# A change to a kernel

A Trainium2 kernel in raw Bass for eight cores. Each change is traced through the code before it is run; then its result is given, and at the end why.

## The inputs

From the reference program:

~~~python
kernel_name = 'mk_conv_preact_d2_conv_nchw384_r4_d43596'
_drawn_inputs = setup_inputs
def setup_inputs(seed: int=0):
    np.random.seed(seed)
    _w = jnp.asarray
    def _rec_inputs():
        import jax
        import jax.numpy as jnp
        _gk = jax.random.key(seed)
        x = -0.0001538 + 1 * jax.random.normal(jax.random.fold_in(_gk, 1), (16, 96, 32, 32), jnp.float32)
        return x
    x = _rec_inputs()
    def _L0_conv_setup():
        import jax, jax.numpy as jnp
        import numpy as np
        B, C, H, W = (16, 96, 32, 32)
        NUM_HEADS = 8
        HEAD_DIM = C // NUM_HEADS
        SCALE = HEAD_DIM ** (-0.5)
        key = jax.random.key(seed)
        k0, k1, k2, k3 = jax.random.split(key, 4)
        s = 0.02
        return {'x': jax.random.normal(k0, (B, C, H, W), dtype=jnp.float32), 'w_qkv': jax.random.normal(k1, (3 * C, C), dtype=jnp.float32) * s, 'w_proj': jax.random.normal(k2, (C, C), dtype=jnp.float32) * s, 'b_proj': jax.random.normal(k3, (C,), dtype=jnp.float32) * s}
    _L0_conv_all = _L0_conv_setup()
    _L0_conv_in = {k: v for k, v in _L0_conv_all.items() if k in ('w_qkv', 'w_proj', 'b_proj')}
    del _L0_conv_all
    def _L1_conv_setup():
        import jax, jax.numpy as jnp
        import numpy as np
        B, C, H, W = (32, 96, 28, 28)
        E, HID, K = (4, 96, 2)
        key = jax.random.key(seed)
        ks = jax.random.split(key, 5)
        x = jax.random.normal(ks[0], (B, C, H, W), jnp.float32)
        gate_w = jax.random.normal(ks[1], (C, E), jnp.float32) * 0.02
        gate_b = jnp.zeros((E,), jnp.float32)
        w1 = jax.random.normal(ks[2], (E, HID, C), jnp.float32) * 0.02
        b1 = jnp.zeros((E, HID), jnp.float32)
        w2 = jax.random.normal(ks[3], (E, C, HID), jnp.float32) * 0.02
        b2 = jnp.zeros((E, C), jnp.float32)
        return {'x': x, 'gate_w': gate_w, 'gate_b': gate_b, 'w1': w1, 'b1': b1, 'w2': w2, 'b2': b2}
    _L1_conv_all = _L1_conv_setup()
    _L1_conv_in = {k: v for k, v in _L1_conv_all.items() if k in ('gate_w', 'gate_b', 'w1', 'b1', 'w2', 'b2')}
    del _L1_conv_all
    return {'x': x, 'L0_conv_w_qkv': _L0_conv_in['w_qkv'], 'L0_conv_w_proj': _L0_conv_in['w_proj'], 'L0_conv_b_proj': _L0_conv_in['b_proj'], 'L1_conv_gate_w': _L1_conv_in['gate_w'], 'L1_conv_gate_b': _L1_conv_in['gate_b'], 'L1_conv_w1': _L1_conv_in['w1'], 'L1_conv_b1': _L1_conv_in['b1'], 'L1_conv_w2': _L1_conv_in['w2'], 'L1_conv_b2': _L1_conv_in['b2']}
def setup_inputs(seed=0):
    import zlib
    import numpy as np
    out = dict(_drawn_inputs(seed))
    spreads = {'L1_conv_gate_b': (0.0, 0.8), 'L1_conv_b1': (0.0, 0.324), 'L1_conv_b2': (0.0, 0.1)}
    factors = {'L0_conv_w_qkv': 8.0,
     'L0_conv_w_proj': 8.0,
     'L0_conv_b_proj': 3.049,
     'L1_conv_gate_w': 8.0}
    for name, (base, spread) in spreads.items():
        noise = np.random.default_rng([zlib.crc32(name.encode()), seed]).standard_normal(out[name].shape)
        drawn = base * np.exp(spread * noise) if base else spread * noise
        out[name] = jnp.asarray(drawn.astype(out[name].dtype))
    for name, factor in factors.items():
        out[name] = (out[name] * factor).astype(out[name].dtype)
    return out
~~~

## The kernel

This version passes the check below. Parts that the changes do not touch are left out, as marked.

~~~python
import struct
from contextlib import ExitStack
import concourse.bass as bass
from concourse import mybir
ALU = mybir.AluOpType
ACT = mybir.ActivationFunctionType
AX = mybir.AxisListType
F32 = mybir.dt.float32
BF16 = mybir.dt.bfloat16
I32 = mybir.dt.int32
CORES = 8
B, C, H, W = 16, 96, 32, 32
OWN = B // CORES
OTHERS = B - OWN
PASSES = OTHERS // OWN
N = H * W
NH, D = 8, 12
HG = 4
UNITS = NH // HG
GROUP = D * HG
SCALE = float(D) ** -0.5
P = 128
HALF = 512
HALVES = N // HALF
KT = N // P
QT = HALF // P
PARTS = 3
# ... lines 28 to 30 left out
VW = 32
LW = VW // UNITS
DW = NH * HALF // P
E, HID, K = 4, 96, 2
BLK = E * HID // P
# ... lines 36 to 40 left out
DURING_SEARCH = OWN
ROUNDS = 2 * OWN
STEPS = KT * UNITS * HALVES
ALL = OWN * STEPS
UNIT = KT
NUNITS = ALL // UNIT
HSTEPS = UNITS * KT
LEAD = 11
SLOTS = ALL + LEAD
SHARED = HG * QT
MAXIMA = tuple((u, 0, QT, UNIT * u) for u in range(NUNITS))
# ... lines 52 to 60 stand in the diff
def steps_end(m):
    _, _, tiles, first = MAXIMA[m]
    return first + tiles * UNIT // QT
def attended(slot):
    return slot - LEAD if slot >= LEAD else None
def searched(t):
    return SHARED + HG * (t - UNIT)
LATE = HG * (ALL - LEAD)
LATE_RING = (SC, SC + 1, SC + 2, MXB, MXB + 1, MXB + 2)
# ... lines 70 to 72 left out
    before = [n for n in range(i) if SCORE_BANKS[n] == SCORE_BANKS[i]]
# ... lines 74 to 87 left out
Y_BANKS = (MXB, MXB + 1, MXB + 2, ACC, MXB)
# ... lines 89 to 91 left out
def redo(b, what, half=None):
    return REDO * b + what if half is None else REDO * b + REDO_HALF + 6 * half + what
def misc_jobs(mixing):
    at = {}
    def put(slot, *job):
        at.setdefault(slot, []).append(job)
    for r in range(OWN):
        put(FIRST_MEANS + 2 * r, "mean", r)
# ... lines 100 to 106 stand in the diff
    put(NORM, "mean", OWN)
    put(GATE, "gate", 0)
    if mixing:
        for i, slot in enumerate(HIDDEN_SLOTS):
            put(slot, "hidden", i)
        put(TURN, "turn", 0)
    put(SLOTS, "den")
    put(SLOTS + 0.5, "inverse den")
    put(SLOTS + 1, "proj", OWN * HALVES - 1)
# ... lines 116 to 119 left out
        for half in range(HALVES):
# ... lines 121 to 124 left out
def wait(eng, sem, value):
    if value > 0:
        eng.wait_ge(sem, value)
def search_place(t, i):
    _, tile, tiles, first = MAXIMA[share(t)]
    h, r = divmod(HG * (t - first) + i, tiles * HALVES)
    return h, tile + r // HALVES, r % HALVES
def attention_mixture_kernel(nc, x, x_rest, wqk, wv, wp, gw, gb, w1, b1, w2, b2, b2_tiles, ident, gavg, spread_den,
                             one_row, expert_rows, out):
    with ExitStack() as ctx:
# ... lines 135 to 139 left out
        def sem(name):
            pass_sems.append(fixed(name))
            return pass_sems[-1]
        ps = ctx.enter_context(nc.psum_tensor("ps", [P, 8, HALF], F32))
        X = sb("X", [C, OWN, N])
        xn = sb("xn", [C, OWN, N])
        Qs = sb("Qs", [P, OWN, HALVES, UNITS, HG, HALF], BF16)
# ... lines 147 to 153 stand in the diff
        acc_sb = [sb(f"acc_sb{i}", [P, HALF]) for i in range(HALVES)]
        den = [sb(f"den{i}", [P, HALF]) for i in range(HALVES)]
        lc = [sb(f"lc{i}", [P, DW]) for i in range(HALVES)]
# ... lines 157 to 163 stand in the diff
        negm = [sb(f"negm{i}", [P, MR]) for i in range(2)]
        mts = sb("mts", [MR, P])
        mparts = sb("mparts", [MR, PARTS, P], BF16)
        identity = sb("identity", [P, P])
        gavg_sb = sb("gavg_sb", [C, C])
        wqk_sb = sb("wqk_sb", [C, 2, C])
# ... lines 170 to 180 left out
        ones = sb("ones", [P, P])
# ... lines 182 to 193 left out
        scale = sb("scale", [P, OWN, KT])
# ... lines 195 to 211 left out
        q_dram = nc.dram_tensor("q_scratch", (OWN, HALVES, PARTS, UNITS, D, HG * HALF), BF16).ap()
        k_dram = nc.dram_tensor("k_scratch", (OWN, PARTS, UNITS, D, HG * N), BF16).ap()
# ... lines 214 to 216 left out
        w_mean, w_qk, w_in = fixed("w_mean"), fixed("w_qk"), fixed("w_in")
# ... lines 218 to 223 left out
        queued, shifted = fixed("queued"), sem("shifted")
        saved, more_in, redone, stored_again = fixed("saved"), fixed("more_in"), fixed("redone"), fixed("stored_again")
        x_in = [[sem(f"x_in{b}{i}") for i in range(HALVES)] for b in range(OWN)]
        chain_v, chain_p = sem("chain_v"), sem("chain_p")
        gn_in, gn_lg, gn_sd, gn_out = sem("gn_in"), sem("gn_lg"), sem("gn_sd"), sem("gn_out")
# ... lines 229 to 238 stand in the diff
        misc_ready, misc_out = sem("misc_ready"), sem("misc_out")
        mx_ready, max_done, negm_ready = sem("mx_ready"), sem("max_done"), sem("negm_ready")
        mparts_ready = sem("mparts_ready")
        mrow_in = [sem(f"mrow_in{i}") for i in range(2)]
        st_ready, exp_done, pv_done, acc_out = sem("st_ready"), sem("exp_done"), sem("pv_done"), sem("acc_out")
        lc_in, rl_ready, r_out, l_in = sem("lc_in"), sem("rl_ready"), sem("r_out"), sem("l_in")
        den_ready, on_ready = sem("den_ready"), sem("on_ready")
        first_spread, first_spread_out = sem("first_spread"), sem("first_spread_out")
        h_xn, e_in, e_out = sem("h_xn"), sem("e_in"), sem("e_out")
        scale_ready, cnt_in = sem("scale_ready"), sem("cnt_in")
        hid_ready, hid_out = sem("hid_ready"), sem("hid_out")
# ... lines 250 to 262 stand in the diff
        block = ctx.enter_context(nc.Block())
# ... lines 264 to 279 stand in the diff
                sp.wait_ge(q_out[b][half], q_stored(b, half))
                for c in range(PARTS):
                    sp.dma_start(Qs[c * PARTS * D:(c + 1) * PARTS * D, b, half, g].rearrange("p h n -> p (h n)"),
                                 q_dram[b, half, :, g].rearrange("k d n -> d k n")).then_inc(q_in[b][half][g], 16)
            def place_max(m):
                u, tile, tiles, _ = MAXIMA[m]
                b, half, g = unit(u)
                for k in range(PARTS):
                    sp.wait_ge(mparts_ready, PARTS * m + k + 1)
                    sp.dma_start(Qs[PAIRS + k:PAIRS + k + 1, b, half, g, :, tile * P:(tile + tiles) * P],
                                 mparts[0:HG * tiles, k, :]).then_inc(mrow_in[m % 2], 16)
            def collect_den(hh):
                half = hh % HALVES
                sp.wait_ge(acc_out, hh + 1)
                sp.dma_start(lc[half][:], acc_sb[half][D:P:LW, :]).then_inc(lc_in, 16)
            def spread_den_rows(hh):
                half = hh % HALVES
                sp.wait_ge(rl_ready, hh + 1)
                sp.dma_start(r_dram[half].rearrange("h (c w) -> (h c) w", w=DW), lc[half][:]).then_inc(r_out, 16)
# ... lines 299 to 330 stand in the diff
                todo[3 * UNIT + 1] = [(load_image_parts, 1)]
                for slot in sorted(todo):
# ... lines 333 to 339 stand in the diff
                    load_q(0, half, g)
            def store_image(qk):
                sp.wait_ge(parts_ready, PARTS * (qk + 1))
                if qk == 0:
                    for half in range(HALVES):
                        store_q(1, half)
                else:
                    for k in range(PARTS):
                        store_k(1, k)
# ... lines 349 to 356 left out
            def load_image(b, src):
                for half in range(HALVES):
                    cols = slice(half * HALF, (half + 1) * HALF)
# ... lines 360 to 402 left out
        def _(pe):
            def run_pass(mixing):
                jobs, number = misc_jobs(mixing)
                def turn(*job):
                    wait(pe, misc_out, number[job])
                def mean(r):
# ... lines 409 to 411 left out
                    turn("mean", r)
                    pe.matmul(ps[0:C, MISC, 0:GRP * HALVES * 6], same[:],
                              placed[:, r].rearrange("c t k -> c (t k)"), start=True, stop=True).then_inc(misc_ready, 1)
                def keep_warm(n, bank):
                    for _ in range(n):
                        pe.matmul(ps[:, bank, :], warm[:, 0:P], warm[:, P:], start=True, stop=True)
                def project_pad(qk, half, i):
# ... lines 419 to 449 stand in the diff
                    turn("v", b, i)
                    n = KT // 2
                    for k in range(n):
                        kt = i * n + k
                        mm = pe.matmul(ps[:, MISC, k * C:(k + 1) * C], xn[:, b, kt * P:(kt + 1) * P], wv_sb[:],
                                       start=True, stop=True)
                    mm.then_inc(misc_ready, 1)
# ... lines 457 to 465 stand in the diff
                    rows = HG * MAXIMA[m][2]
                    pe.wait_ge(negm_ready, m + 1)
                    turn("max", m)
                    pe.transpose(ps[0:rows, MISC, 0:P], negm[m % 2][:, 0:rows], identity[:]).then_inc(misc_ready, 1)
                def proj(hh):
# ... lines 471 to 473 left out
                    pe.matmul(ps[0:C, MISC, :], wp_sb[:], on[hh % HALVES][:],
                              start=True, stop=True).then_inc(misc_ready, 1)
                def den_():
                    pe.wait_ge(acc_out, OWN * HALVES)
                    turn("den")
                    for q in range(QT):
                        mm = pe.matmul(ps[:, MISC, q * NH:(q + 1) * NH], acc_sb[1][:, q * P:(q + 1) * P],
                                       spread_sb[:, 0:P:LW], start=True, stop=True)
                    mm.then_inc(misc_ready, 1)
                def inverse_den():
                    pe.wait_ge(den_ready, 1)
                    turn("inverse den")
                    for q in range(QT):
                        mm = pe.matmul(ps[:, MISC, q * P:(q + 1) * P], den_rows[:, q * P:(q + 1) * P], identity[:],
                                       start=True, stop=True)
                    mm.then_inc(misc_ready, 1)
                def gate(b):
                    turn("gate", b)
                    for t in range(KT):
                        if t % QT == 0:
                            pe.wait_ge(h_xn, HALVES * b + t // QT + 1)
                        mm = pe.matmul(ps[:, MISC, t * E:(t + 1) * E], xn[:, b, t * P:(t + 1) * P], gw_sb[:],
# ... lines 496 to 541 left out
                def do_jobs(slot):
                    for job in jobs.get(slot, ()):
                        does[job[0]](*job[1:])
                def score_t(a, j):
                    m = share(a)
                    u, tile, tiles, first = MAXIMA[m]
# ... lines 548 to 558 left out
                    elif searched is not None:
                        pe.wait_ge(max_done, searched + 1)
                    for n in range(QT // tiles):
                        kt = (a - first) * (QT // tiles) + n
                        mm = pe.matmul(ps[:, bank, n * queries:(n + 1) * queries],
                                       Ks[0:ROWS, b, g, j, kt * P:(kt + 1) * P],
                                       Qs[0:ROWS, b, half, g, j, tile * P:tile * P + queries], start=True, stop=True)
                    mm.then_inc(st_ready, 1)
                def score_m(t, i):
                    u, tile, tiles, first = MAXIMA[share(t)]
                    b, half, g = unit(u)
                    h, qt, kh = search_place(t, i)
                    m = searched(t) + i
# ... lines 572 to 578 stand in the diff
                def prob_v(a, part):
                    u, tile, tiles, first = MAXIMA[share(a)]
                    b, half, g = unit(u)
                    queries = tiles * P
                    several = QT // tiles
                    todo = {1: (0,), 2: (1,), 3: (2, 3)}[part] if several == QT else (0,) if part == (2 if a < LATE // HG else 3) else ()
# ... lines 585 to 592 stand in the diff
                        pe.wait_ge(exp_done, HG * (a + 1))
                    for n in todo:
                        kt = (a - first) * several + n
                        for j in range(HG):
                            mm = pe.matmul(ps[VW * j:VW * (j + 1), ACC, tile * P:tile * P + queries],
                                           V[b][:, kt, HG * g + j, :], probs[:, a % 2, j, n * queries:(n + 1) * queries],
                                           start=a % HSTEPS == 0 and n == 0, stop=a % HSTEPS == HSTEPS - 1)
                        if n == several - 1:
                            mm.then_inc(pv_done, 1)
                for bank in PAD_BANKS:
                    keep_warm(2, bank)
                keep_warm(2, MXB)
                do_jobs(FIRST_MEANS)
                keep_warm(8, MXB)
                project_pad(0, 0, 0)
# ... lines 608 to 628 stand in the diff
                        pe.wait_ge(second_out, len(PIECES))
                    for j in range(HG):
                        if a is not None:
                            score_t(a, j)
                        if slot < ALL:
                            score_m(slot, j)
                        if a and j:
# ... lines 636 to 641 stand in the diff
                for j in range(1, HG):
                    prob_v(ALL - 1, j)
                done, spreads = 0, 0
                for slot, more, halves, idle in TAIL:
                    do_jobs(slot)
                    if mixing:
                        for n in range(done, done + more):
# ... lines 649 to 677 left out
            with pe.If(done == 0):
# ... lines 679 to 684 left out
                for b in range(OWN):
# ... lines 686 to 688 left out
                    for half in range(HALVES):
# ... lines 690 to 704 left out
                        for q in range(QT):
                            mm = pe.matmul(ps[0:C, MXB + 1, q * P:(q + 1) * P], b2_tiles_sb[:, half * QT + q], coef_t[:],
# ... lines 707 to 709 left out
        def _(act):
            def run_pass(mixing):
                jobs, number = misc_jobs(mixing)
                def left(*job):
                    act.wait_ge(misc_ready, number[job] + 1)
                def deviation(r):
                    it = slice(r, r + 1)
                    act.wait_ge(misc_out, number["mean", r] + 1)
                    nc.scalar.activation(lg[:, it], mv[:, r, 1:2], ACT.Ln, bias=eps[:]).then_inc(gn_lg, 1)
                    act.wait_ge(gn_lg, r + 1)
                    nc.scalar.activation(sc[:, it], lg[:, it], ACT.Exp, scale=-0.5).then_inc(gn_sd, 1)
                def v(b, i):
# ... lines 722 to 725 left out
                    src = ps[:, MISC, 0:n * C].rearrange("p (k h d) -> p k h d", k=n, d=D)
                    for g in range(UNITS):
                        heads = slice(HG * g, HG * (g + 1))
                        ins = nc.scalar.copy(V[b][:, i * n:(i + 1) * n, heads, LW * g:LW * g + D], src[:, :, heads, :])
                    ins.then_inc(misc_out, 1)
# ... lines 731 to 737 stand in the diff
                    rows = HG * MAXIMA[m][2]
                    left("max", m)
                    wait(act, mparts_ready, PARTS * m)
                    nc.scalar.copy(mts[0:rows], ps[0:rows, MISC, 0:P]).then_inc(misc_out, 1)
                def turn_(b):
                    left("turn", b)
                    nc.scalar.copy(scale_t[:, b], ps[0:KT, MISC, 0:P]).then_inc(misc_out, 1)
                def spread(b, half):
                    left("spread", b, half)
                    nc.scalar.copy(scale_c[:, b, half * HALF:(half + 1) * HALF], ps[0:C, MISC, :]).then_inc(misc_out, 1)
                does = {"v": v, "max": max_, "turn": turn_, "spread": spread}
                def do_jobs(slot):
                    for job in jobs.get(slot, ()):
                        if job[0] in does:
                            does[job[0]](*job[1:])
# ... lines 753 to 758 left out
                def copy_acc(hh):
                    act.wait_ge(pv_done, HSTEPS * (hh + 1))
# ... lines 761 to 803 stand in the diff
                        if a is not None and a < ALL:
                            if j == 0:
                                wait(act, pv_done, a - 1)
                            if a == 0 and j == 0:
                                act.wait_ge(max_done, SHARED)
                            act.wait_ge(st_ready, HG * a + j + 1)
                            nc.scalar.activation(probs[:, a % 2, j, :], ps[:, SCORE_BANKS[HG * a + j], :], ACT.Exp,
                                                 scale=SCALE).then_inc(exp_done, 1)
# ... lines 812 to 853 left out
            with act.If(done == 0):
# ... lines 855 to 859 left out
                for b in range(OWN):
                    act.wait_ge(redone, redo(b, REDO_COPY))
                    nc.scalar.copy(coef_t[:], ps[0:E * KT, MISC, 0:P]).then_inc(redone, 1)
                    for half in range(HALVES):
                        cols = slice(half * HALF, (half + 1) * HALF)
# ... lines 865 to 870 left out
        def _(dve):
            def over_e(v):
                return v.unsqueeze(2).broadcast_to([P, KT, E])
            def run_pass(mixing):
                jobs, number = misc_jobs(mixing)
# ... lines 876 to 880 left out
                def left(*job):
                    dve.wait_ge(misc_ready, number[job] + 1)
                def item_stats(r, half):
                    return nc.vector.bn_stats(stats[:, r, half, :], X[:, r % OWN, half * HALF:(half + 1) * HALF])
                def gather(r):
                    if r == 0:
                        dve.wait_ge(place_in, 16)
                    nc.vector.tensor_tensor(
                        placed[:, r], stats[:, r].rearrange("c h k -> c (h k)").unsqueeze(1).broadcast_to([C, GRP, HALVES * 6]),
                        place[:].unsqueeze(2).broadcast_to([C, GRP, HALVES * 6]), ALU.mult).then_inc(gn_in, 1)
                def mean(r):
                    it = slice(r, r + 1)
                    left("mean", r)
# ... lines 894 to 900 stand in the diff
                    dve.wait_ge(gn_sd, r + 1)
                    link(nc.vector.scalar_tensor_tensor(out=nt[:, it], in0=sc[:, it], scalar=var[:, it], in1=sc[:, it],
                                                        op0=ALU.mult, op1=ALU.mult))
                    link(nc.vector.tensor_scalar(nt[:, it], nt[:, it], -0.5, 1.5, ALU.mult, ALU.add))
                    link(nc.vector.tensor_tensor(sc[:, it], sc[:, it], nt[:, it], ALU.mult))
                    nc.vector.scalar_tensor_tensor(out=bi[:, it], in0=mv[:, r, 0:1], scalar=-1.0, in1=sc[:, it],
                                                   op0=ALU.mult, op1=ALU.mult).then_inc(gn_out, 1)
                    dve.wait_ge(gn_out, r + 1)
                def normalise(r, half):
# ... lines 910 to 927 stand in the diff
                    b, half = divmod(hh, HALVES)
                    cols = slice(half * HALF, (half + 1) * HALF)
                    left("proj", hh)
                    nc.vector.tensor_tensor(X[:, b, cols], ps[0:C, MISC, :], X[:, b, cols], ALU.add).then_inc(misc_out, 1)
                    dve.wait_ge(misc_out, number["proj", hh] + 1)
# ... lines 933 to 939 left out
                def den_():
                    left("den")
                    nc.vector.reciprocal(den_t[:], ps[:, MISC, 0:QT * NH]).then_inc(misc_out, 1)
                    dve.wait_ge(misc_out, number["den",] + 1)
# ... lines 944 to 1007 left out
                def count():
                    left("count")
                    nc.vector.tensor_scalar(raised[:], ps[:, MISC, 0:K * E], 0.5, None, ALU.is_gt).then_inc(misc_out, 1)
                    dve.wait_ge(misc_out, number["count",] + 1)
                does = {"mean": mean, "proj": proj, "den": den_,
                        "inverse den": inverse_den, "gate": gate, "hidden": hidden, "count": count}
                def do_jobs(slot):
                    for job in jobs.get(slot, ()):
                        if job[0] in does:
                            does[job[0]](*job[1:])
# ... lines 1018 to 1022 left out
                    gather(b)
                image_stats(0)
                do_jobs(FIRST_MEANS)
# ... lines 1026 to 1043 stand in the diff
                for slot in range(UNIT, SLOTS + 1):
                    if slot < ALL:
                        m = share(slot)
                        u, tile, tiles, _ = MAXIMA[m]
                        for i in range(HG):
                            n = searched(slot) + i
                            h, qt, kh = search_place(slot, i)
                            dve.wait_ge(mx_ready, n + 1)
                            nc.vector.tensor_reduce(hm[u % 2][:, h, qt, kh:kh + 1], ps[:, MXB + n % ROT, :],
                                                    AX.X, ALU.max).then_inc(max_done, 1)
                        if slot + 1 == steps_end(m):
                            dve.wait_ge(max_done, searched(slot + 1))
                            if m >= 2:
                                dve.wait_ge(misc_ready, number["max", m - 2] + 1)
# ... lines 1058 to 1113 left out
            with dve.If(done == 0):
# ... lines 1115 to 1127 left out
                for b in range(OWN):
# ... lines 1129 to 1137 left out
                    for half in range(HALVES):
                        cols = slice(half * HALF, (half + 1) * HALF)
# ... lines 1140 to 1146 left out
        def _(pool):
            def run_pass(mixing):
                jobs, number = misc_jobs(mixing)
# ... lines 1150 to 1154 left out
                def split(dst, src, done):
                    one = ones[0:src.shape[0], 0:1].broadcast_to(list(src.shape))
                    for i in range(PARTS - 1):
                        done[1] += 1
                        nc.gpsimd.tensor_tensor(dst[i], src, one, ALU.mult).then_inc(done[0], 1)
                        pool.wait_ge(done[0], done[1])
                        if i < PARTS - 2:
# ... lines 1162 to 1168 stand in the diff
                    if m:
                        pool.wait_ge(mrow_in[(m - 1) % 2], 16 * PARTS * ((m - 1) // 2 + 1))
                    split([mparts[0:rows, i, :] for i in range(PARTS)], mts[0:rows], max_parts)
                def split_qk(which):
                    pool.wait_ge(second_out, 2 if which == 1 else 4)
                    if which == 0:
# ... lines 1175 to 1182 stand in the diff
                    pool.wait_ge(l_in, 16 * (hh + 1))
                    if hh >= HALVES:
                        pool.wait_ge(misc_ready, number["proj", hh - HALVES] + 1)
                    nc.gpsimd.tensor_tensor(on[half][:], acc_sb[half][:], den[half][:], ALU.mult).then_inc(on_ready, 1)
                todo = {}
                for m in range(len(MAXIMA)):
# ... lines 1189 to 1205 stand in the diff
                    for do, which in todo[slot]:
                        do(which)
                if mixing:
                    for half in range(HALVES):
                        cols = slice(half * HALF, (half + 1) * HALF)
                        pool.wait_ge(y_out, half + 1)
                        nc.gpsimd.tensor_tensor(res[:, 0, cols], res[:, 0, cols], X[:, 0, cols], ALU.add).then_inc(res_ready[0], 1)
# ... lines 1213 to 1226 left out
            done = pool.value_load(complete[0:1, 0:1], min_val=0, max_val=1)
# ... lines 1228 to 1270 left out
    for core in range(CORES):
# ... lines 1272 to 1280 left out
~~~

## The check

Each version is built for the chip and then run in the instruction-level simulator with its race detector on. The run must end, and the outputs must be finite and agree with the reference within bounds. A version can fail by a data race, a semaphore race, a deadlock, NaN or inf, wrong values, a read of memory that it has not written, or a refusal by the build. The simulator fills memory that was never written with NaN and refuses most reads of bytes that still belong to an earlier tile.

## Change 1, to the kernel above

~~~diff
--- before.py
+++ after.py
@@ -52,9 +52,12 @@
 SC, MXB, ACC, MISC = 0, 3, 6, 7
 ROT = 3
 PAD_BANKS = (SC, SC + 1, SC + 2)
-PIECE_BANKS = (MXB + 2, ACC, ACC, ACC)
-SECOND_BANKS = (SC, SC + 1, SC + 2, ACC)
-SECOND = {UNIT: (0,), UNIT + 1: (1,), UNIT + 2: (2, 3)}
+RING = 4
+DIFFER_BANKS = (SC, SC + 1, SC + 2, MISC)
+HALF_BANKS = (MXB, MXB + 1, MXB + 2, ACC)
+LATER_BANK = SC
+SECOND_BANKS = (SC + 1, SC + 2, ACC, SC)
+SECOND = {UNIT: (0,), UNIT + 1: (1, 2), UNIT + 2: (3,)}
 FIRST_MEANS = -5
 def share(t):
     return max(m for m, (_, _, _, first) in enumerate(MAXIMA) if first <= t)
@@ -100,7 +103,7 @@
     for m in range(len(MAXIMA)):
         put(steps_end(m), "max", m)
     for i in range(2):
-        put(UNIT - 2 + i, "v", 0, i)
+        put(UNIT + i, "v", 0, i)
         put(UNIT + 1 + i, "v", 1, i)
     for hh in range(OWN * HALVES - 1):
         put(acc_slot(hh) + 8, "proj", hh)
@@ -147,7 +150,10 @@
         Ks = sb("Ks", [P, OWN, UNITS, HG, N], BF16)
         V = [sb(f"V{i}", [P, KT, NH, VW]) for i in range(OWN)]
         qkf = sb("qkf", [C, 2, N])
-        rest = qkf[:].rearrange("c w (i n) -> c (w i) n", n=HALF)
+        first = Qs[:, 1].rearrange("p i g h n -> p (i g h n)").bitcast(F32)
+        k_first, q0, kd = first[:, 0:N], first[:, N:N + HALF], first[:, N + HALF:2 * N]
+        k0, k1 = k_first[:, 0:HALF], k_first[:, HALF:N]
+        k_rest, q_rest = first[:, 2 * N:3 * N], first[:, 3 * N:3 * N + HALF]
         parts_all = sb("parts_all", [P, 2, PARTS, N], BF16)
         parts = parts_all[0:C]
         probs = sb("probs", [P, 2, HG, HALF])
@@ -157,7 +163,7 @@
         den_t = sb("den_t", [P, QT * NH])
         den_rows = sb("den_rows", [P, QT * P])
         on = [sb(f"on{i}", [P, HALF]) for i in range(HALVES)]
-        q0, k1, kd = on[0], den[0], den[1]
+        q_later = on[1][0:C]
         raise_by = probs[:].rearrange("p t h n -> p (t h) n")
         MR = HG * QT
         hm = [sb(f"hm{i}", [P, HG, QT, HALVES]) for i in range(2)]
@@ -229,10 +235,12 @@
         xn_first, xn_ready = [sem(f"xn_first{i}") for i in range(HALVES)], sem("xn_ready")
         pad_mm, q0_ready, k1_ready, kd_ready = sem("pad_mm"), sem("q0_ready"), sem("k1_ready"), sem("kd_ready")
         differ, raised_by = sem("differ"), sem("raised_by")
-        first_mm, first_hi, first_rest = sem("first_mm"), sem("first_hi"), sem("first_rest")
-        first_mid, first_mid_p, first_parts = sem("first_mid"), sem("first_mid_p"), sem("first_parts")
+        k0_ready, k_parts, q_parts = sem("k0_ready"), sem("k_parts"), sem("q_parts")
+        k_hi, k_sub, k_mid, q_hi, q_sub, q_mid = (
+            sem(n) for n in ("k_hi", "k_sub", "k_mid", "q_hi", "q_sub", "q_mid"))
+        later_mm, later_out, later_parts = sem("later_mm"), sem("later_out"), sem("later_parts")
         second_mm, second_out, parts_ready = sem("second_mm"), sem("second_out"), sem("parts_ready")
-        k_out = [[sem(f"k_out{b}{k}") for k in range(PARTS)] for b in range(OWN)]
+        k_out = [sem(f"k_out{b}") for b in range(OWN)]
         q_out = [[sem(f"q_out{b}{i}") for i in range(HALVES)] for b in range(OWN)]
         k_in = [[sem(f"k_in{b}{g}") for g in range(UNITS)] for b in range(OWN)]
         q_in = [[[sem(f"q_in{b}{i}{g}") for g in range(UNITS)] for i in range(HALVES)] for b in range(OWN)]
@@ -250,13 +258,14 @@
         y_ready, y_out = sem("y_ready"), sem("y_out")
         res_ready = [sem(f"res_ready{b}") for b in range(OWN)]
         PIECES = ((1, 0), (1, 1), (0, 0), (0, 1))
-        K_PIECES, Q_PIECES = (0, 1), (2, 3)
         WEIGHTS = ((wv_sb, wv), (identity, ident), (wp_sb, wp), (gw_sb, gw), (w1_sb, w1), (b1_sb, b1), (w2_sb, w2),
                    (b2_sb, b2), (spread_sb, spread_den), (one_row_sb, one_row))
         W_ALL = 16 * (len(WEIGHTS) + 1)
         WEIGHTS_MORE = ((expert_sb, expert_rows), (b2_tiles_sb, b2_tiles))
+        def k_stored(b):
+            return 16 * (HG if b == 0 else PARTS)
         def q_stored(b, half):
-            return 16 * PARTS if (b, half) == (0, 0) else 16
+            return 16 * HG if (b, half) == (0, 0) else 16
         def unit(u):
             b, i = divmod(u, HALVES * UNITS)
             return b, i // UNITS, i % UNITS
@@ -264,16 +273,18 @@
         @block.sync
         def _(sp):
             def store_k(b, k):
-                sp.dma_start(k_dram[b, k].rearrange("g d (h n) -> (g d h) n", n=N), parts[:, 1, k]).then_inc(
-                    k_out[b][k], 16)
-            def store_q_part(b, half, k):
-                sp.dma_start(q_dram[b, half, k].rearrange("g d (h n) -> (g d h) n", n=HALF),
-                             parts[:, 0, k, half * HALF:(half + 1) * HALF]).then_inc(q_out[b][half], 16)
+                sp.dma_start(k_dram[b, k].rearrange("g d (h n) -> (g d h) n", n=N), parts[:, 1, k]).then_inc(k_out[b], 16)
+            def store_k_first(j):
+                sp.dma_start(k_dram[0, :, :, :, j * N:(j + 1) * N].rearrange("k g d n -> (g d) k n"),
+                             parts_all[VW * j:VW * j + UNITS * D, 1]).then_inc(k_out[0], 16)
+            def store_q_first(j):
+                sp.dma_start(q_dram[0, 0, :, :, :, j * HALF:(j + 1) * HALF].rearrange("k g d n -> (g d) k n"),
+                             parts_all[VW * j:VW * j + UNITS * D, 0, :, 0:HALF]).then_inc(q_out[0][0], 16)
             def store_q(b, half):
                 sp.dma_start(q_dram[b, half].rearrange("k g d (h n) -> (g d h) k n", n=HALF),
                              parts[:, 0, :, half * HALF:(half + 1) * HALF]).then_inc(q_out[b][half], 16)
             def load_k(b, g, k):
-                sp.wait_ge(k_out[b][k], 16)
+                sp.wait_ge(k_out[b], k_stored(b))
                 sp.dma_start(Ks[k * PARTS * D:(k + 1) * PARTS * D, b, g].rearrange("p h n -> p (h n)"),
                              k_dram[b, k, g].unsqueeze(1).broadcast_to([D, PARTS, HG * N])).then_inc(k_in[b][g], 16)
             def load_q(b, half, g):
@@ -299,32 +310,28 @@
                 sp.wait_ge(r_out, 16 * (hh + 1))
                 sp.dma_start(den[half][:], r_dram[half].unsqueeze(1).broadcast_to([NH, LW, HALF])).then_inc(l_in, 16)
             def run_pass():
-                sp.wait_ge(first_hi, len(K_PIECES))
-                store_k(0, 0)
-                sp.wait_ge(first_mid, len(K_PIECES))
-                store_k(0, 1)
-                sp.wait_ge(first_hi, len(K_PIECES) + 1)
-                store_q_part(0, 0, 0)
-                sp.wait_ge(first_parts, len(K_PIECES))
-                store_k(0, 2)
-                sp.wait_ge(first_mid_p, 1)
-                store_q_part(0, 0, 1)
+                sp.wait_ge(k_hi, 1)
+                sp.wait_ge(k_mid, 1)
+                sp.wait_ge(k_parts, 1)
+                for j in range(HG):
+                    store_k_first(j)
+                sp.wait_ge(q_hi, 1)
+                sp.wait_ge(q_mid, 1)
+                sp.wait_ge(q_parts, 1)
+                for j in range(HG):
+                    store_q_first(j)
                 sp.wait_ge(key_ones, 1)
-                for k in range(PARTS):
-                    load_k(0, 1, k)
-                sp.wait_ge(first_parts, len(K_PIECES) + 1)
-                store_q_part(0, 0, 2)
-                load_q(0, 0, 1)
-                for k in range(PARTS):
-                    load_k(0, 0, k)
-                load_q(0, 0, 0)
+                for g in (1, 0):
+                    for k in range(PARTS):
+                        load_k(0, g, k)
+                    load_q(0, 0, g)
                 todo = {}
                 for m in range(len(MAXIMA)):
                     todo.setdefault(steps_end(m) + 0.5, []).append((place_max, m))
                 for hh in range(OWN * HALVES - 1):
                     todo.setdefault(acc_slot(hh) + 0.6, []).append((collect_den, hh))
                     todo.setdefault(acc_slot(hh) + 3.6, []).append((spread_den_rows, hh))
-                todo[UNIT] = [(store_half, 1), (load_half, 1)]
+                todo[UNIT + 1] = [(store_half, 1), (load_half, 1)]
                 todo[2 * UNIT + 1] = [(store_image, 0)]
                 todo[2 * UNIT + 2] = [(load_image_parts, 0)]
                 todo[3 * UNIT] = [(store_image, 1)]
@@ -333,7 +340,7 @@
                     for do, which in todo[slot]:
                         do(which)
             def store_half(half):
-                sp.wait_ge(first_parts, len(PIECES))
+                sp.wait_ge(later_parts, PARTS)
                 store_q(0, half)
             def load_half(half):
                 for g in range(UNITS):
@@ -419,31 +426,30 @@
                     pe.wait_ge(w_qk, 16)
                     pe.wait_ge(xn_first[half], 1)
                     for j in range(HG):
-                        mm = pe.matmul(ps[VW * j:VW * j + D, PAD_BANKS[i], :], wqk_sb[:, qk, j:GROUP:HG],
+                        mm = pe.matmul(ps[VW * j:VW * j + UNITS * D, PAD_BANKS[i], :], wqk_sb[:, qk, j:C:HG],
                                        xn[:, 0, half * HALF:(half + 1) * HALF], start=True, stop=True)
                     mm.then_inc(pad_mm, 1)
-                def project_first(i):
-                    which, half = PIECES[i]
-                    if i in Q_PIECES:
-                        pe.wait_ge(first_rest, i)
-                    pe.matmul(ps[0:C, PIECE_BANKS[i], :], wqk_sb[:, which, :], xn[:, 0, half * HALF:(half + 1) * HALF],
-                              start=True, stop=True).then_inc(first_mm, 1)
                 def difference(n):
                     qt, j = divmod(n, HG)
                     if n == 0:
                         pe.wait_ge(q0_ready, 1)
                         pe.wait_ge(k1_ready, 1)
+                        pe.wait_ge(k0_ready, 1)
                         pe.wait_ge(kd_ready, 1)
-                    wait(pe, raised_by, n - ROT + 1)
-                    pe.matmul(ps[:, SC + n % ROT, :], q0[VW * j:VW * j + D, qt * P:(qt + 1) * P],
+                    if DIFFER_BANKS[n % RING] == MISC and n < RING:
+                        pe.wait_ge(misc_out, number["mean", 1] + 1)
+                    wait(pe, raised_by, n - RING + 1)
+                    pe.matmul(ps[:, DIFFER_BANKS[n % RING], :], q0[VW * j:VW * j + D, qt * P:(qt + 1) * P],
                               kd[VW * j:VW * j + D, :], start=True, stop=True).then_inc(differ, 1)
                 def score_half(n):
                     qt, j = divmod(n, HG)
-                    if MXB + n % ROT == PIECE_BANKS[0] and n < ROT:
-                        pe.wait_ge(first_rest, 1)
-                    wait(pe, max_done, n - ROT + 1)
-                    pe.matmul(ps[:, MXB + n % ROT, :], q0[VW * j:VW * j + D, qt * P:(qt + 1) * P],
+                    wait(pe, max_done, n - RING + 1)
+                    pe.matmul(ps[:, HALF_BANKS[n % RING], :], q0[VW * j:VW * j + D, qt * P:(qt + 1) * P],
                               k1[VW * j:VW * j + D, :], start=True, stop=True).then_inc(mx_ready, 1)
+                def project_later():
+                    pe.wait_ge(raised_by, SHARED)
+                    pe.matmul(ps[0:C, LATER_BANK, :], wqk_sb[:, 0, :], xn[:, 0, HALF:N],
+                              start=True, stop=True).then_inc(later_mm, 1)
                 def v(b, i):
                     if b == 1:
                         pe.wait_ge(xn_ready, 1)
@@ -457,9 +463,10 @@
                 def project_second(i):
                     which, half = PIECES[i]
                     pe.wait_ge(xn_ready, 1)
-                    if i == 0:
-                        pe.wait_ge(raised_by, SHARED)
-                        pe.wait_ge(first_rest, len(PIECES))
+                    if SECOND_BANKS[i] == ACC:
+                        pe.wait_ge(max_done, SHARED)
+                    elif SECOND_BANKS[i] == LATER_BANK:
+                        pe.wait_ge(later_out, 1)
                     pe.matmul(ps[0:C, SECOND_BANKS[i], :], wqk_sb[:, which, :], xn[:, 1, half * HALF:(half + 1) * HALF],
                               start=True, stop=True).then_inc(second_mm, 1)
                 def max_(m):
@@ -572,7 +579,10 @@
                     if t % UNIT == 0 and i == 0:
                         pe.wait_ge(k_in[b][g], 16 * PARTS)
                         pe.wait_ge(q_in[b][half][g], 16 * PARTS)
-                    wait(pe, max_done, m - ROT + 1)
+                    if m < SHARED + ROT:
+                        pe.wait_ge(max_done, SHARED - RING + m % ROT + 1)
+                    else:
+                        pe.wait_ge(max_done, m - ROT + 1)
                     pe.matmul(ps[:, MXB + m % ROT, :], Qs[0:PAIRS, b, half, g, h, qt * P:(qt + 1) * P],
                               Ks[0:PAIRS, b, g, h, kh * HALF:(kh + 1) * HALF],
                               start=True, stop=True).then_inc(mx_ready, 1)
@@ -585,8 +595,6 @@
                     if part == 1:
                         if a % STEPS == 0:
                             pe.wait_ge(misc_out, number["v", b, 1] + 1)
-                        if a == 0:
-                            pe.wait_ge(first_rest, len(PIECES))
                         if a % HSTEPS == 0:
                             wait(pe, acc_out, a // HSTEPS)
                     if todo:
@@ -608,21 +616,13 @@
                 project_pad(1, 1, 1)
                 do_jobs(FIRST_MEANS + 2)
                 project_pad(1, 0, 2)
-                for i in K_PIECES:
-                    project_first(i)
                 for n in range(SHARED + 2):
-                    if n == 5:
-                        project_first(2)
-                    if n == 10:
-                        project_first(3)
-                    if n == 13:
-                        pe.wait_ge(w_in, W_ALL)
-                        do_jobs(UNIT - 2)
                     if n < SHARED:
                         difference(n)
                     if n >= 2:
                         score_half(n - 2)
-                do_jobs(UNIT - 1)
+                project_later()
+                pe.wait_ge(w_in, W_ALL)
                 for slot in range(UNIT, SLOTS):
                     a = attended(slot)
                     if a == 0:
@@ -636,6 +636,8 @@
                             prob_v(a - 1, j)
                         if j == 2:
                             do_jobs(slot)
+                        if a is None:
+                            keep_warm(2, SECOND_BANKS[SECOND[slot][-1]])
                     for i in SECOND.get(slot, ()):
                         project_second(i)
                 keep_warm(3, SCORE_BANKS[HG * (ALL - 1) - 1])
@@ -731,7 +733,6 @@
                 def second_qk(i):
                     which, half = PIECES[i]
                     act.wait_ge(second_mm, i + 1)
-                    act.wait_ge(first_parts, len(PIECES))
                     nc.scalar.copy(qkf[:, which, half * HALF:(half + 1) * HALF], ps[0:C, SECOND_BANKS[i], :]).then_inc(
                         second_out, 1)
                 def max_(m):
@@ -761,43 +762,38 @@
                     wait(act, on_ready, hh - 1)
                     nc.scalar.copy(acc_sb[hh % HALVES][:], ps[:, ACC, :]).then_inc(acc_out, 1)
                 deviation(0)
-                def first_mid_part(i):
-                    which, half = PIECES[i]
-                    act.wait_ge(first_rest, i + 1)
-                    nc.scalar.copy(parts[:, which, 1, half * HALF:(half + 1) * HALF], rest[:, i]).then_inc(first_mid, 1)
-                def first_hi_part(i):
-                    which, half = PIECES[i]
-                    act.wait_ge(first_mm, i + 1)
-                    nc.scalar.copy(parts[:, which, 0, half * HALF:(half + 1) * HALF],
-                                   ps[0:C, PIECE_BANKS[i], :]).then_inc(first_hi, 1)
                 def raise_(n):
                     act.wait_ge(differ, n + 1)
                     wait(act, max_done, n - 2 * HG + 1)
-                    nc.scalar.activation(raise_by[:, n % (2 * HG)], ps[:, SC + n % ROT, :], ACT.Relu).then_inc(raised_by, 1)
+                    nc.scalar.activation(raise_by[:, n % (2 * HG)], ps[:, DIFFER_BANKS[n % RING], :],
+                                         ACT.Relu).then_inc(raised_by, 1)
                 act.wait_ge(gn_out, 1)
                 nc.scalar.activation(xn[:, 0, HALF:N], X[:, 0, HALF:N], ACT.Identity, bias=bi[:, 0:1],
                                      scale=sc[:, 0:1]).then_inc(xn_first[1], 1)
                 act.wait_ge(pad_mm, 2)
-                nc.scalar.copy(k1[:], ps[:, PAD_BANKS[1], :]).then_inc(k1_ready, 1)
+                nc.scalar.copy(k1, ps[:, PAD_BANKS[1], :]).then_inc(k1_ready, 1)
                 deviation(1)
-                first_hi_part(0)
-                first_hi_part(1)
-                raise_(0)
-                first_mid_part(0)
-                raise_(1)
-                first_mid_part(1)
-                for n in range(2, SHARED):
+                act.wait_ge(pad_mm, 3)
+                nc.scalar.copy(k0, ps[:, PAD_BANKS[2], :]).then_inc(k0_ready, 1)
+                act.wait_ge(k0_ready, 1)
+                act.wait_ge(k1_ready, 1)
+                nc.scalar.copy(parts_all[:, 1, 0], k_first).then_inc(k_hi, 1)
+                for n in range(SHARED):
                     raise_(n)
-                    if n == 4:
-                        first_hi_part(2)
-                    if n == 8:
-                        first_hi_part(3)
-                    if n == SHARED - 2:
-                        do_jobs(UNIT - 2)
+                    if n == 0:
+                        act.wait_ge(q0_ready, 1)
+                        nc.scalar.copy(parts_all[:, 0, 0, 0:HALF], q0).then_inc(q_hi, 1)
+                    if n == 3:
+                        act.wait_ge(k_sub, 1)
+                        nc.scalar.copy(parts_all[:, 1, 1], k_rest).then_inc(k_mid, 1)
+                    if n == 5:
+                        act.wait_ge(q_sub, 1)
+                        nc.scalar.copy(parts_all[:, 0, 1, 0:HALF], q_rest).then_inc(q_mid, 1)
+                act.wait_ge(later_mm, 1)
+                nc.scalar.copy(q_later, ps[0:C, LATER_BANK, :]).then_inc(later_out, 1)
                 act.wait_ge(gn_out, 2)
                 nc.scalar.activation(xn[:, 1, :], X[:, 1, :], ACT.Identity, bias=bi[:, 1:2],
                                      scale=sc[:, 1:2]).then_inc(xn_ready, 1)
-                do_jobs(UNIT - 1)
                 for slot in range(UNIT, SLOTS + 1):
                     a = attended(slot)
                     for j in range(HG):
@@ -894,7 +890,7 @@
                     nc.vector.bn_aggr(mv[:, r], ps[0:C, MISC, 0:GRP * HALVES * 6]).then_inc(misc_out, 1)
                     dve.wait_ge(misc_out, number["mean", r] + 1)
                     link(nc.vector.tensor_scalar(var[:, it], mv[:, r, 1:2], EPS, None, ALU.add))
-                    if r != DURING_SEARCH:
+                    if r not in (1, DURING_SEARCH):
                         inverse(r)
                 def inverse(r):
                     it = slice(r, r + 1)
@@ -910,18 +906,12 @@
                     cols = slice(half * HALF, (half + 1) * HALF)
                     return nc.vector.tensor_scalar(xn[:, r % OWN, cols], X[:, r % OWN, cols], sc[:, r:r + 1],
                                                    bi[:, r:r + 1], ALU.mult, ALU.add)
-                def first_rest_of(i):
-                    which, half = PIECES[i]
-                    dve.wait_ge(first_hi, i + 1)
-                    nc.vector.tensor_tensor(rest[:, i], ps[0:C, PIECE_BANKS[i], :],
-                                            parts[:, which, 0, half * HALF:(half + 1) * HALF],
-                                            ALU.subtract).then_inc(first_rest, 1)
                 def largest(n):
                     qt, j = divmod(n, HG)
                     dve.wait_ge(raised_by, n + 1)
                     dve.wait_ge(mx_ready, n + 1)
                     tile_ = raise_by[:, n % (2 * HG)]
-                    nc.vector.tensor_tensor_reduce(out=tile_, in0=ps[:, MXB + n % ROT, :], in1=tile_, scale=1.0,
+                    nc.vector.tensor_tensor_reduce(out=tile_, in0=ps[:, HALF_BANKS[n % RING], :], in1=tile_, scale=1.0,
                                                    scalar=LEAST, op0=ALU.add, op1=ALU.max,
                                                    accum_out=hm[0][:, j, qt, 0:1]).then_inc(max_done, 1)
                 def proj(hh):
@@ -1026,18 +1016,14 @@
                 normalise(0, 0).then_inc(xn_first[0], 1)
                 image_stats(1)
                 dve.wait_ge(pad_mm, 1)
-                nc.vector.tensor_copy(q0[:], ps[:, PAD_BANKS[0], :]).then_inc(q0_ready, 1)
+                nc.vector.tensor_copy(q0, ps[:, PAD_BANKS[0], :]).then_inc(q0_ready, 1)
                 do_jobs(FIRST_MEANS + 2)
                 dve.wait_ge(pad_mm, 3)
                 dve.wait_ge(k1_ready, 1)
-                nc.vector.tensor_tensor(kd[:], ps[:, PAD_BANKS[2], :], k1[:], ALU.subtract).then_inc(kd_ready, 1)
-                first_rest_of(0)
-                first_rest_of(1)
-                for qt in range(QT):
-                    for j in range(HG):
-                        largest(HG * qt + j)
-                    if qt < len(Q_PIECES):
-                        first_rest_of(Q_PIECES[qt])
+                nc.vector.tensor_tensor(kd, ps[:, PAD_BANKS[2], :], k1, ALU.subtract).then_inc(kd_ready, 1)
+                inverse(1)
+                for n in range(SHARED):
+                    largest(n)
                 dve.wait_ge(max_done, SHARED)
                 nc.vector.tensor_scalar(negm[0][:].rearrange("p (h t) -> p h t", h=HG), hm[0][:, :, :, 0], -1.0, None,
                                         ALU.mult).then_inc(negm_ready, 1)
@@ -1162,7 +1148,7 @@
                             link(nc.gpsimd.tensor_tensor(src, src, dst[i], ALU.subtract))
                     done[1] += 1
                     nc.gpsimd.tensor_tensor(dst[PARTS - 1], src, dst[PARTS - 2], ALU.subtract).then_inc(done[0], 1)
-                max_parts, qk_parts = [mparts_ready, 0], [parts_ready, 0]
+                max_parts, qk_parts, half_parts = [mparts_ready, 0], [parts_ready, 0], [later_parts, 0]
                 def split_max(m):
                     rows = HG * MAXIMA[m][2]
                     pool.wait_ge(misc_out, number["max", m] + 1)
@@ -1175,8 +1161,7 @@
                         for half in range(HALVES):
                             pool.wait_ge(q_out[0][half], q_stored(0, half))
                     else:
-                        for k in range(PARTS):
-                            pool.wait_ge(k_out[0][k], 16)
+                        pool.wait_ge(k_out[0], k_stored(0))
                     split([parts[:, which, i, :] for i in range(PARTS)], qkf[:, which], qk_parts)
                 def normalise_out(hh):
                     half = hh % HALVES
@@ -1189,17 +1174,21 @@
                     todo.setdefault(steps_end(m), []).append((split_max, m))
                 for hh in range(OWN * HALVES - 1):
                     todo.setdefault(acc_slot(hh) + 7.5, []).append((normalise_out, hh))
-                for i, (which, half) in enumerate(PIECES):
+                def first_sub(rest, src, hi, ready, done):
+                    pool.wait_ge(ready, 1)
+                    nc.gpsimd.tensor_tensor(rest, src, hi, ALU.subtract).then_inc(done, 1)
+                def first_lo(lo, rest, mid, ready, done):
+                    pool.wait_ge(ready, 1)
+                    nc.gpsimd.tensor_tensor(lo, rest, mid, ALU.subtract).then_inc(done, 1)
+                def split_later(half):
+                    pool.wait_ge(later_out, 1)
                     cols = slice(half * HALF, (half + 1) * HALF)
-                    if i in K_PIECES:
-                        pool.wait_ge(first_mid, i + 1)
-                    else:
-                        pool.wait_ge(first_rest, i + 1)
-                        nc.gpsimd.tensor_tensor(parts[:, which, 1, cols], rest[:, i],
-                                                ones[0:C, 0:1].broadcast_to([C, HALF]), ALU.mult).then_inc(first_mid_p, 1)
-                        pool.wait_ge(first_mid_p, i - len(K_PIECES) + 1)
-                    nc.gpsimd.tensor_tensor(parts[:, which, 2, cols], rest[:, i], parts[:, which, 1, cols],
-                                            ALU.subtract).then_inc(first_parts, 1)
+                    split([parts[:, 0, i, cols] for i in range(PARTS)], q_later, half_parts)
+                first_sub(k_rest, k_first, parts_all[:, 1, 0], k_hi, k_sub)
+                first_sub(q_rest, q0, parts_all[:, 0, 0, 0:HALF], q_hi, q_sub)
+                first_lo(parts_all[:, 1, 2], k_rest, parts_all[:, 1, 1], k_mid, k_parts)
+                first_lo(parts_all[:, 0, 2, 0:HALF], q_rest, parts_all[:, 0, 1, 0:HALF], q_mid, q_parts)
+                todo[UNIT + 1] = [(split_later, 1)]
                 todo[UNIT + 2] = [(split_qk, 0)]
                 todo[2 * UNIT + 2] = [(split_qk, 1)]
                 for slot in sorted(todo):
~~~

### Trace

1. Hunks in order.
   - Constants: `RING` 4, `DIFFER_BANKS` (0,1,2,7), `HALF_BANKS` (3,4,5,6), `LATER_BANK` 0, new `SECOND_BANKS` (1,2,6,0) and `SECOND`.
   - Job "v",0,i moves from slots 6,7 to 8,9.
   - `first`, an F32 view of `Qs[:, 1]`, holds `k_first`, `q0`, `kd`, `k_rest`, `q_rest`; `q_later` is `on[1][0:C]`.
   - Semaphores are replaced, and `k_out` becomes one per image.
   - SP gets `store_k_first`, `store_q_first` and new waits; `todo` key 8 becomes 9.
   - PE: 24-column pads, four-bank rings, `project_later`, new `score_m` wait, `keep_warm` in slots 8 to 10.
   - ACT: `k0` copy, hi and mid parts, `later_out`.
   - DVE: `inverse(1)` after `kd`, plain `largest` loop.
   - Pool: `first_sub`, `first_lo`, `split_later`.

2. Does the view fit? `Qs[:, 1]` has 2*2*4*512 = 8192 bf16, or 4096 F32. The last piece ends at 3N+HALF = 3584. There is no space growth. Semaphores: six go and `k_out` falls from 6 to 2, while twelve arrive, a net of +2. The total is not printed.

3. Pad contents. `wqk_sb[:, qk, j:C:HG]` has 96/4 = 24 columns. The older `j:GROUP:HG` gave the 12 of unit 0, so the column order is (g d h) and rows VW*j..+12 remain unit 0, as `difference` and `score_half` expect. Full-bank copies also read rows 24..31 of each quadrant. Those were written by `keep_warm(2, bank)` for each of `PAD_BANKS`, which covers 128 rows with finite data.

4. DRAM stores. `k_dram[0, :, :, :, j*N:(j+1)*N]` becomes (g d) k n = [24,3,1024], and the source `parts_all[32j:32j+24, 1]` has the same shape. Four DMAs give 64 = `k_stored(0)`. For image 1, three give 48 = `k_stored(1)`. `q_stored(0,0)` is 64. Each consumer waits for the full total, so the Trainium skill's warning about partial counts on a shared semaphore is not met.

5. The k and q splits. ACT writes k1 and k0, waits both, writes the hi part (`k_hi`). Pool waits and subtracts (`k_sub`); ACT at n=3 waits and writes mid (`k_mid`); Pool writes lo (`k_parts`). SP waits `k_hi`, `k_mid` and `k_parts`. The q chain is the same, starting from `act.wait_ge(q0_ready, 1)` and continuing at n=5. Pool order is k_sub, q_sub, k lo, q lo. ACT order is k_hi, q_hi, k_mid, q_mid. No cycle appears. All Pool operands are in SBUF.

6. Difference ring. n=3 writes MISC. Its last reader is DVE's `bn_aggr` for mean 1, closed by `pe.wait_ge(misc_out, number["mean", 1] + 1)`. n=4 waits `raised_by` 1 and n=15 waits 12. Bank SC+2 was read by both `kd` and `k0`, and n=0 waits `kd_ready` and `k0_ready`. After the ring, `project_later` waits `raised_by` 16 before any job writes MISC again.

7. Half ring. `score_half(3)` writes ACC; n=4 waits `max_done` 1. Handover to `score_m`: m=16 uses bank MXB+1, last read as n=13, and waits 12+1+1 = 14. m=17 waits 15 for n=14, and m=18 waits 13 for n=12. m=19 is past 16+3 and waits 17. Correct in each case.

8. `raise_by` reuse: `raise_(8)` waits `max_done` 1; `largest(n)` waits both `raised_by` and `mx_ready`. PE is two steps ahead and no ring wait exceeds what the others can supply: `difference(7)` needs `raised_by` 4, free of `max_done`. No deadlock.

9. `inverse(1)` waits `gn_sd` 2, which ACT's `deviation(1)` produces from `misc_out` of mean 1. On ACT `deviation(1)` stands before the `k0` copy. `gn_out` reaches 2 before ACT's `xn` image-1 write.

10. Do two engines meet in bank SC+2? ACT copies `k0` after `pad_mm` 3. DVE computes `kd` from the same bank after `pad_mm` 3 and `k1_ready`. No printed line orders these. Both are reads, so the values cannot depend on order. The Trainium skill's page on PSUM states that the chip raises a collision for two engines on one bank and quadrant, reads included, so this is a real hazard on silicon. A read-read pair is not a data race in the ordinary sense; whether the simulator's detector counts it is not shown. It remains the main risk.

11. `keep_warm` in slots 8 to 10. Slot 8 writes SC+1 after `raised_by` 16. Slot 9 writes ACC before `project_second(2)` waits, but slot 8's m=19 wait of `max_done` 17 already covers `largest(15)`. Slot 10 writes SC before the explicit `later_out` wait. Is ACT's read of SC finished? `project_second(0)` in slot 8 waited `xn_ready`, raised by the ACT instruction issued after the `q_later` copy. The skill describes ScalarE as strict FIFO, so completion of the later one covers the earlier read, though through no direct wait.

12. Second projections. i=0 uses SC+1, i=1 SC+2, i=2 ACC, i=3 SC. At a=0 (slot 11) PE waits `second_out` 4 before scores use those banks, which also covers ACC for `prob_v` in slot 12. The removed `first_parts` wait in `second_qk` guarded `rest` inside `qkf`, which no longer exists.

13. Later half. `split_later` uses `on[1]` on Pool, and Pool's own `normalise_out(1)` reuses it much later. `split` increments `later_parts` three times; SP waits PARTS. Columns 512..1023 of `parts` are disjoint from the first q stores. `split_qk(0)` waits both `q_out` totals, 64 and 16. Pool order 8, 9, 10 and SP order 8.5, 9 feed each other without a cycle.

14. Reuse of `Qs[:, 1]`. Its loads follow `parts_ready` and `q_out[1]`. `split_qk` waits `second_out`, which follows `second_mm` on PE after all `difference` and `score_half` reads. Pool's own reads precede it on Pool. Ordered.

15. Jobs v at 8 and 9: PE runs them after `w_in`. `prob_v` of a=0 waits `misc_out` for "v",0,1, done at slot 9. All engines use the same job table, so the numbering agrees.

16. Weighing: no certain fault was found. The riskiest new access is `k0` beside `kd` in bank SC+2, closed against the next write by the `k0_ready` and `kd_ready` waits but not against each other. Next is `keep_warm` on SC, closed by `xn_ready`. The forecast is a pass, with a PSUM conflict report as the main alternative.

Verdict before the run: it passes the check (chance of passing: 64 in 100).

### Result

The version failed with a data race.

~~~text
PsumBankConflict: PSUM bank conflict (core 0): DVE READ(ps) and the earlier Activation READ(ps) both use PSUM bank 2, partitions 0-31, and nothing orders them: the earlier instruction is Activation instruction #10 and engine DVE is only synchronized with Activation instructions through #7.
Prior Instruction I-3827 : ACT TensorCopy wait:S[pad_mm]>=3 out=[dt.float32@Qs_set+4096:[[8192, 128], [1, 512]]] in=[dt.float32@ps_set+1024:[[4096, 128], [1, 512]]]  update:S[k0_ready]++1
Current Instruction I-5350 : DVE TensorTensor wait:S[k1_ready]>=1 out=[dt.float32@Qs_set+5632:[[8192, 128], [1, 512]]] in=[dt.float32@ps_set+1024:[[4096, 128], [1, 512]], dt.float32@Qs_set+4608:[[8192, 128], [1, 512]]] op=AluOpType.subtract  update:S[kd_ready]++1
~~~

## Trying a fix

Step 10 found this fault. Its pair is Activation instruction #10 (I-3827, the `k0` copy) and I-5350 (the DVE `kd` subtract), both reading bank 2. DVE's `k1_ready` wait synchronizes through #7 only, so it must also wait for `k0_ready`.

~~~diff
--- before.py
+++ after.py
@@ -1020,4 +1020,5 @@
                 do_jobs(FIRST_MEANS + 2)
                 dve.wait_ge(pad_mm, 3)
+                dve.wait_ge(k0_ready, 1)
                 dve.wait_ge(k1_ready, 1)
                 nc.vector.tensor_tensor(kd, ps[:, PAD_BANKS[2], :], k1, ALU.subtract).then_inc(kd_ready, 1)
~~~

The `kd` read now starts after the `k0` copy completes. No cycle arises: `deviation(1)`, ahead of that copy on ACT, needs only the mean 1 job that DVE has already done, and `inverse(1)` comes later on DVE. No count or space changes. The remaining risk is a second fault hidden by this one, in the left-out lines or in the `keep_warm` writes, whose order on SC rests on `xn_ready`. Chance of passing: 80 in 100.

The patched version passed the check.

The run confirms that a `k0_ready` wait on DVE cures the fault in the simulator; it was not run on a chip. "it must also wait for `k0_ready`" is too strong: some order between the two readers is required, and ACT waiting for `kd_ready` before its `k0` copy would supply one too. The patch gives up the overlap of `kd` with `deviation(1)` as well, since ACT runs both activations before that copy.

## Why change 1 failed

The rule is in the Trainium skill's page on PSUM and in the message: two engines may not touch one bank and quadrant together, reads included. Before the change, `kd` was the only printed reader of that pad result, so no order between readers was needed.

A chip would be harmed when the reads overlap: that page measured ScalarE-read against VectorE-read raising the error, with mostly wrong data. This kernel on a chip: not run.

The trace in hindsight. Step 10 found the exact pair and stated that nothing orders it, then gave the finding away. It called both accesses "reads, so the values cannot depend on order" and said a read-read pair "is not a data race in the ordinary sense". The first claim holds for two reads one after the other, in either order, but not for two that overlap, and nothing there keeps them apart: the very page it cited says colliding readers mostly get wrong data. The second does not decide the check: the result files this read-read pair under data races. The check's text does not say so beforehand, but an unordered pair that the page names as a hardware error was ground to forecast a failure.

Step 16 itself noted that the `k0_ready` and `kd_ready` waits in `difference` protect against the next write and not the two readers from each other, yet it wrote "no certain fault was found" and forecast a pass. The recounts in steps 2, 7 and 11 hold: semaphores +2, `max_done` waits 14, 15, 13 and 17, and the warm-up banks. The patched version passed with those parts unchanged.

To carry over. When a change gives a PSUM bank a second reader on another engine, look for an order between the two readers themselves, by a direct wait or by a chain of waits through other instructions. A shared wait on the producer puts neither reader after the other, and on trn2 ScalarE and VectorE reads of one bank and quadrant collide.
